# A change to a kernel

A Trainium2 kernel in raw Bass. Each change is traced through the code before it is run; then its result is given, and at the end why.

## The inputs

From the reference program:

~~~python
kernel_name = 'mk_gnn_ffn_d1_gnn_r8_443c77'
~~~

The reference program's inputs, by name, type and shape:

~~~text
x: float32 [6250, 256]
src: int32 [100000]
dst: int32 [100000]
L0_gnn_W: float32 [256, 256]
L0_gnn_a_src: float32 [8, 32]
L0_gnn_a_dst: float32 [8, 32]
L0_gnn_bias: float32 [256]
L0_ffn_W1: float32 [256, 1024]
L0_ffn_b1: float32 [1024]
L0_ffn_Wg: float32 [1024, 8]
L0_ffn_bg: float32 [8]
L0_ffn_Wd: float32 [8, 1024, 256]
L0_ffn_bd: float32 [8, 256]
~~~

## The kernel

This version passes the check below. Parts that the changes do not touch are left out, as marked.

~~~python
from contextlib import ExitStack
import numpy as np
import concourse.bass as bass
# ... lines 4 to 9 stand in the diff
AX = mybir.AxisListType
P = 128
NODES, EDGES, F = 6250, 100000, 256
HEADS, CH = 8, 32
HID, EXPERTS = 1024, 8
SLOPE, EPS = 0.2, 1e-5
NODE_TILES = -(-NODES // P)
GROUP = 4
GROUPS = -(-NODE_TILES // GROUP)
TILES = GROUPS * GROUP
LAST = NODES - (NODE_TILES - 1) * P
EDGE_TILES = -(-EDGES // P)
PAIRS = EDGE_TILES + NODE_TILES - 1
BATCH = 8
# ... lines 24 to 26 left out
RING = 4
BANKS = 4
# ... lines 29 to 35 stand in the diff
SORTED = SORTED_TILES * P
SPREAD = 40.0
HUGE = 3e38
GUARD = 1e-16 * float(np.exp(-SPREAD))
class Steps:
    def __init__(self, eng, sem):
        self.eng, self.sem, self.n = eng, sem, 0
    def then(self, ins):
        self.n += 1
        ins.then_inc(self.sem, 1)
        self.eng.wait_ge(self.sem, self.n)
def build(nc, x, src, dst, W, a_src, a_dst, bias, W1, b1, Wg, bg, Wd, bd, out):
    ctx = ExitStack()
    with ctx:
        def dram(name, shape, dt=F32):
            return nc.dram_tensor(name, shape, dt, kind="Internal").ap()
        def sb(name, shape, dt=F32):
            return ctx.enter_context(nc.sbuf_tensor(name, shape, dt))
        m = Shared()
# ... lines 55 to 64 stand in the diff
        m.iota_p = sb("iota_p", [P, 1])
        m.stats = sb("stats", [P, TILES, 6])
# ... lines 67 to 96 stand in the diff
def scope(nc):
    ctx = ExitStack()
    sem = lambda name: ctx.enter_context(nc.semaphore(name))
    sb = lambda name, shape, dt=F32: ctx.enter_context(nc.sbuf_tensor(name, shape, dt))
    ps = lambda name, shape=(P, 512): ctx.enter_context(nc.psum_tensor(name, list(shape), F32))
    return ctx, sem, sb, ps
# ... lines 103 to 119 left out
    ctx, sem, sb, ps = scope(nc)
# ... lines 121 to 138 left out
        first = sb("first", [P, PAIR_COLS])
# ... lines 140 to 143 left out
        bank = [ps(f"tab{k}") for k in range(8)]
        s_fill, s_pad, s_edges, s_last = sem("fill"), sem("pads_stored"), sem("edges_stored"), sem("lasts_loaded")
# ... lines 146 to 149 left out
        block = ctx.enter_context(nc.Block())
        @block.sync
        def _(sp):
            sp.dma_start(m.src_d[0:EDGES].rearrange("(a b) -> a b", a=16), src.rearrange("(a b) -> a b", a=16)).then_inc(s_edges, 16)
            sp.dma_start(m.dst_d[0:EDGES].rearrange("(a b) -> a b", a=16), dst.rearrange("(a b) -> a b", a=16)).then_inc(s_edges, 16)
            n = (EDGE_TILES - 1) * P
            with nc.allow_non_contiguous_dma(reason="the last destination of every full edge tile"):
                sp.dma_start(last_i[0:1, :], dst[0:n].rearrange("(t e) -> t e", e=P)[:, P - 1:P].rearrange("t a -> a t")).then_inc(s_last, 16)
            sp.wait_ge(s_fill, 2)
            sp.dma_start(m.src_d[EDGES:].rearrange("(a b) -> a b", b=PADC), pad_src[:, :]).then_inc(s_pad, 16)
            sp.dma_start(m.dst_d[EDGES:].rearrange("(a b) -> a b", b=PADC), pad_dst[:, :]).then_inc(s_pad, 16)
# ... lines 161 to 227 left out
def project(nc, m, x, W, a_src, a_dst):
    ctx, sem, sb, ps = scope(nc)
    with ctx:
# ... lines 231 to 234 left out
        wt = sb("wt", [P, KF, F + 2 * HEADS])
        xn = sb("xn", [P, GROUP, F])
        xt = sb("xt", [P, GROUP, F])
# ... lines 238 to 243 left out
        low = [ps(f"pt{k}") for k in range(4)]
        high = [ps(f"pm{k}") for k in range(4)]
# ... lines 246 to 248 left out
        s_xn, s_xfree, s_t, s_xt, s_mm, s_h = sem("xn_ready"), sem("xn_free"), sem("xn_transposed"), sem("xt_ready"), sem("h_done"), sem("h_kept")
        s_rows, s_ext, s_extT, s_extd, s_extb = (sem("rows_stored"), sem("extremes_ready"), sem("extremes_turned"),
            sem("extremes_diagonal"), sem("extremes_everywhere"))
        block = ctx.enter_context(nc.Block())
        @block.sync
        def _(sp):
            sp.wait_ge(s_xz, 1)
            full = (NODE_TILES - 1)
            for t0 in range(0, full, 12):
                sp.dma_start(m.xres[:, t0:t0 + 12, :], x[t0 * P:(t0 + 12) * P, :].rearrange("(t p) c -> p t c", p=P)).then_inc(s_x, 16)
            sp.dma_start(m.xres[0:LAST, full, :], x[full * P:, :]).then_inc(s_x, 16)
            with sp.Fori(0, GROUPS) as g:
                sp.wait_ge(s_h, (g + 1) * GROUP)
                sp.dma_start(m.rows_d[bass.ds(g * GROUP * P, GROUP * P), :].rearrange("(t p) c -> p t c", p=P),
                             m.acc[:, bass.ds(g * GROUP, GROUP), :]).then_inc(s_rows, 16)
        @block.gpsimd
        def _(g):
            g.memset(m.xres[:, NODE_TILES - 1:, :], 0.0).then_inc(s_xz, 1)
# ... lines 267 to 279 left out
        def _(v):
# ... lines 281 to 286 left out
            for k in range(KF):
                for n in range(2):
                    h0 = n * HEADS + k * (P // CH)
                    last = v.tensor_scalar(a_blk[:, k, h0:h0 + P // CH], head4[:, :], a_col[:, k, n:n + 1], None, ALU.mult)
# ... lines 291 to 298 stand in the diff
            v.sem_inc(s_var, 1)
            v.wait_ge(s_sd, 1)
            chain.then(v.reciprocal(m.rstd[:, :], m.rstd[:, :]))
            with v.Fori(0, GROUPS) as g:
                for k in range(GROUP):
                    t = g * GROUP + k
                    v.tensor_scalar(xn[:, k, :], m.xres[:, bass.ds(t, 1), :].squeeze(1), m.mean[:, bass.ds(t, 1)],
                                    m.rstd[:, bass.ds(t, 1)], ALU.subtract, ALU.mult).then_inc(s_xn, 1)
                for k in range(GROUP):
                    t = g * GROUP + k
                    v.wait_ge(s_mm, t + 1)
# ... lines 310 to 316 stand in the diff
            v.wait_ge(s_extT, 1)
            chain.then(v.tensor_reduce(ext_c[:, :], low[0][0:2 * HEADS, 0:P], axis=AX.X, op=ALU.max))
            v.tensor_scalar(ext_d[:, :], m.ident[0:2 * HEADS, 0:2 * HEADS], ext_c[:, 0:1], None, ALU.mult).then_inc(s_extd, 1)
            v.wait_ge(s_extb, 1)
            chain.then(v.tensor_copy(ext_b[:, :], low[1][:, 0:2 * HEADS]))
            dst_s, shift = m.score_t[:, :, 0:HEADS], m.score_t[:, :, HEADS:]
# ... lines 323 to 355 left out
def exact_bounds(nc, m):
    ctx, sem, sb, ps = scope(nc)
    with ctx:
        best = sb("best", [P, TILES, HEADS])
        idx1 = sb("idx1", [P, 1], I32)
        row1 = sb("row1", [P, ROW])
        hot1 = sb("hot1", [P, P])
        off1 = sb("off1", [P, P])
        held = sb("held", [P, HEADS, P])
        top = sb("top", [P, HEADS])
        bank = [ps(f"held_t{k}") for k in range(2)]
        s_i, s_r, s_held, s_t, s_c, s_b = sem("pair_idx_ready"), sem("pair_rows"), sem("held_ready"), sem("held_turned"), sem("pair_step"), sem("dve_step")
        STEPS = 4
        block = ctx.enter_context(nc.Block())
# ... lines 370 to 374 left out
        def _(g):
            with when_wide(g, mybir.EngineType.Pool):
                with g.Fori(0, PAIRS) as p:
                    g.wait_ge(s_i, p + 1)
                    g.nop(nofuse=True)
                    g.indirect_dma_start(out=row1[:, :], out_offset=None, in_=m.rows_d,
                                         in_offset=bass.IndirectOffsetOnAxis(ap=idx1[:, 0:1], axis=0)).then_inc(s_r, 16)
            g.nop(nofuse=True)
        @block.vector
# ... lines 384 to 390 stand in the diff
                    v.wait_ge(s_c, p * STEPS + 1)
                    v.tensor_scalar(off1[:, :], hot1[:, :], HUGE, HUGE, ALU.mult, ALU.subtract).then_inc(s_c, 1)
# ... lines 393 to 399 stand in the diff
                        skip_runtime_bounds_check_because="counts at most 48 turns")[1][0]
                    v.wait_ge(s_t, p + 1)
# ... lines 402 to 413 left out
        def _(pe):
            with when_wide(pe, mybir.EngineType.PE):
                with pe.Fori(0, PAIRS) as p:
                    pe.wait_ge(s_held, p + 1)
                    for h in range(HEADS):
                        last = pe.transpose(bank[h // 4][:, (h % 4) * P:(h % 4 + 1) * P], held[:, h, :], m.ident[:, :])
                    last.then_inc(s_t, 1)
            pe.nop(nofuse=True)
def own_edges(nc, m):
    ctx, sem, sb, ps = scope(nc)
    with ctx:
        own = sb("own", [P, TILES, HEADS])
        rest_b = sb("rest_b", [P, TILES, 2 * HEADS])
        s_chain, s_own, s_ownx = sem("dve_step"), sem("own_ready"), sem("own_exp")
        block = ctx.enter_context(nc.Block())
# ... lines 429 to 435 stand in the diff
            rest = rest_b[:, :, :]
            chain.then(v.tensor_copy(m.score_s[:, 0, :, :], m.score_t[:, :, :]))
            chain.then(v.tensor_tensor(rest, m.score_t[:, :, :], m.score_s[:, 0, :, :], ALU.subtract))
            chain.then(v.tensor_copy(m.score_s[:, 1, :, :], rest))
# ... lines 440 to 451 stand in the diff
        idx = sb("idx", [P, RING, BATCH], I32)
        rows = sb("rows", [P, RING, BATCH, ROW])
        msg = sb("msg", [P, 2, BATCH, ROW])
        hot = sb("hot", [P, 4, BATCH, P])
        hot_t = sb("hot_t", [P, 2, BATCH, P], BF16)
        dst_z = sb("dst_z", [P, 4, BATCH, 2 * HEADS])
# ... lines 458 to 463 left out
        s_dst, s_dz, s_z, s_e, s_msg = sem("dst_scores_ready"), sem("dst_scores_kept"), sem("z_ready"), sem("exp_ready"), sem("msg_ready")
        s_sum, s_acc, s_step = sem("sums_ready"), sem("sums_added"), sem("dve_step")
        block = ctx.enter_context(nc.Block())
# ... lines 467 to 476 left out
        def _(sp):
            pass
        @block.gpsimd
        def _(g):
            def gather(b, r, n):
                h = r % RING
                g.wait_ge(s_idx, b + 1)
                g.nop(nofuse=True)
                for k in range(BATCH):
                    g.indirect_dma_start(out=rows[:, h, k, :], out_offset=None, in_=m.rows_d,
                                         in_offset=bass.IndirectOffsetOnAxis(ap=idx[:, h, k:k + 1], axis=0)).then_inc(s_rows[h], 16)
            all_batches(g, gather)
        @block.scalar
        def _(a):
# ... lines 491 to 498 left out
            def keep_scores(b, r):
                a.wait_ge(s_dst, b + 1)
# ... lines 501 to 507 stand in the diff
            a.sem_inc(s_free, RING)
# ... lines 509 to 515 left out
        def _(v):
            def make_hot(b, r, ks=(0, BATCH)):
                n = ks[1] - ks[0]
                col = m.rel_t[:, bass.ds(b * BATCH + ks[0], n)]
                v.tensor_tensor(hot[:, r % 4, ks[0]:ks[1], :], m.iota[:, 0:P].unsqueeze(1).broadcast_to([P, n, P]),
                                col.unsqueeze(2).broadcast_to([P, n, P]), ALU.is_equal).then_inc(s_hot, 1)
            def add_sum(b, k, node):
# ... lines 523 to 525 left out
                a = m.acc[:, bass.ds(node, 1), :].squeeze(1)
# ... lines 527 to 542 stand in the diff
                v.scalar_tensor_tensor(zz, zz, SLOPE, zz, ALU.mult, ALU.max).then_inc(s_step, 1)
                if not first:
                    add_sum(b - 1, 5, last4[1])
                v.wait_ge(s_step, 2 * b + 2)
                v.tensor_tensor(zz, zz, dst_z[:, r % 4, :, HEADS:], ALU.subtract).then_inc(s_z, 1)
# ... lines 548 to 612 left out
def finish_attention(nc, m, bias):
    ctx, sem, sb, ps = scope(nc)
    with ctx:
        den = sb("den", [P, TILES, HEADS])
        bias_b = sb("bias_b", [P, F])
        s_bias, s_chain, s_var, s_sd = sem("bias_loaded"), sem("dve_step"), sem("variance_ready"), sem("deviation_ready")
        block = ctx.enter_context(nc.Block())
        @block.sync
        def _(sp):
            sp.dma_start(bias_b[:, :], bias.partition_broadcast(P)).then_inc(s_bias, 16)
        @block.scalar
        def _(a):
            a.wait_ge(s_var, 1)
            a.activation(m.rstd[:, :], m.rstd[:, :], ACT.Sqrt).then_inc(s_sd, 1)
# ... lines 627 to 634 stand in the diff
            chain.then(v.tensor_tensor(m.xres[:, :, :], m.xres[:, :, :], a, ALU.add))
# ... lines 636 to 638 left out
            v.sem_inc(s_var, 1)
# ... lines 640 to 642 left out
        def _(g):
            pass
        @block.tensor
        def _(pe):
            pass
def route(nc, m, W1, b1, Wg, bg):
    ctx, sem, sb, ps = scope(nc)
    with ctx:
# ... lines 651 to 657 stand in the diff
        before = sb("before", [P, TILES, EXPERTS])
        tot = sb("tot", [P, TILES, EXPERTS])
# ... lines 660 to 662 left out
        tok_i = sb("tok_i", [P, TILES], I32)
# ... lines 664 to 668 left out
        base = sb("base", [P, EXPERTS])
# ... lines 670 to 706 stand in the diff
        def _(a):
            a.wait_ge(s_w1, 32)
            with a.Fori(0, GROUPS) as g:
                for k in range(KH):
                    a.wait_ge(s_hid, g * KH + k + 1)
                    a.activation(ht[:, k, :], hid[k % 4][:, :], ACT.Gelu, bias=m.b1c[:, k:k + 1]).then_inc(s_ht, 1)
            a.wait_ge(s_max, 1)
            a.activation(logit[:, :, :], logit[:, :, :], ACT.Exp).then_inc(s_exp, 1)
        @block.vector
        def _(v):
            chain = Steps(v, s_chain)
# ... lines 718 to 736 stand in the diff
            chain.then(v.tensor_reduce(seen[:, :], logit[:, :, :], axis=AX.X, op=ALU.max))
            wide = seen[:, :].unsqueeze(2).broadcast_to([P, TILES, EXPERTS])
            v.tensor_tensor(logit[:, :, :], logit[:, :, :], wide, ALU.subtract).then_inc(s_max, 1)
            v.wait_ge(s_exp, 1)
# ... lines 741 to 749 stand in the diff
            for e in range(EXPERTS):
# ... lines 751 to 753 left out
            v.tensor_tensor(onehot[:, :, :], onehot[:, :, :], valid[:, :].unsqueeze(2).broadcast_to([P, TILES, EXPERTS]), ALU.mult).then_inc(s_oh, 1)
# ... lines 755 to 761 stand in the diff
                v.tensor_copy(run[1 - n][:, 0:s, :], run[n][:, 0:s, :])
                chain.then(v.tensor_tensor(run[1 - n][:, s:, :], run[n][:, s:, :], run[n][:, 0:TILES - s, :], ALU.add))
                n, s = 1 - n, 2 * s
            count = run[n][:, TILES - 1, :]
# ... lines 766 to 778 left out
            chain.then(v.tensor_tensor(before[:, :, :], before[:, :, :], tot[:, :, :], ALU.subtract))
# ... lines 780 to 934 stand in the diff
    import numpy as _np
# ... lines 936 to 940 left out
    for name in _INS:
        a = _np.ascontiguousarray(inputs[name])
        arrays[f"in_{name}_dram"] = a
        args.append(nc.dram_tensor(f"in_{name}_dram", a.shape, _mybir.dt.from_np(a.dtype), kind="ExternalInput").ap())
    args.append(nc.dram_tensor("out_dram", (NODES, F), F32, kind="ExternalOutput").ap())
# ... lines 946 to 948 left out
~~~

## The check

Each version is built for the chip and then run in the instruction-level simulator with its race detector on. The run must end, and the outputs must be finite and agree with the reference within bounds. A version can fail by a data race, a semaphore race, a deadlock, NaN or inf, wrong values, a read of memory that it has not written, or a refusal by the build. The simulator fills memory that was never written with NaN and refuses most reads of bytes that still belong to an earlier tile.

## Change 1, to the kernel above

~~~diff
--- before.py
+++ after.py
@@ -4,6 +4,7 @@
 from concourse import mybir
 F32 = mybir.dt.float32
 BF16 = mybir.dt.bfloat16
+F32R = mybir.dt.float32r
 I32 = mybir.dt.int32
 ALU = mybir.AluOpType
 ACT = mybir.ActivationFunctionType
@@ -29,7 +30,11 @@
 PARTS = 3
 PAIR_COLS = -(-(BATCHES + 3) * BATCH // P)
 PAIR_PAD = PAIR_COLS * P
-ROW = F + HEADS
+ROW = HEADS + F
+PROB, TOKEN = ROW + F, ROW + F + 1
+REC = ROW + F + 2
+SREC = REC - HEADS
+PAD_TOKEN = 1 << 14
 PAD_DST = 16384
 KF, KH = F // P, HID // P
 SORTED_TILES = (NODES + EXPERTS * (P - 1)) // P
@@ -55,10 +60,7 @@
         m.rows_d = dram("rows_d", (TILES * P, ROW))
         m.src_d = dram("src_d", (PAIR_PAD * P,), I32)
         m.dst_d = dram("dst_d", (PAIR_PAD * P,), I32)
-        m.sorted_d = dram("sorted_d", (SORTED, F))
-        m.y_d = dram("y_d", (SORTED, F))
-        m.xres = sb("xres", [P, TILES, F])
-        m.acc = sb("acc", [P, TILES, ROW])
+        m.sorted_d = dram("sorted_d", (SORTED, SREC))
         m.ident = sb("ident", [P, P])
         m.ones = sb("ones", [P, P])
         m.iota = sb("iota", [P, PAIR_PAD])
@@ -67,30 +69,30 @@
         m.mean = sb("mean", [P, TILES])
         m.rstd = sb("rstd", [P, TILES])
         m.tmp = sb("tmp", [P, TILES])
-        with ExitStack() as edge:
-            def esb(name, shape, dt=F32):
-                return edge.enter_context(nc.sbuf_tensor(name, shape, dt))
-            m.idx_t = esb("idx_t", [P, PAIR_PAD], I32)
-            m.rel_t = esb("rel_t", [P, PAIR_PAD])
-            m.node_t = esb("node_t", [1, PAIR_PAD], I32)
-            m.score_t = esb("score_t", [P, TILES, 2 * HEADS])
-            m.score_s = esb("score_s", [P, PARTS, TILES, 2 * HEADS], BF16)
-            pair_tables(nc, m, src, dst)
-            m.wide = esb("wide", [1, 1], I32)
-            project(nc, m, x, W, a_src, a_dst)
-            exact_bounds(nc, m)
-            own_edges(nc, m)
-            gather_edges(nc, m)
-        finish_attention(nc, m, bias)
-        m.w1 = sb("w1", [P, KF, HID])
         m.b1c = sb("b1c", [P, KH])
-        m.prob = sb("prob", [P, TILES])
-        m.pos = sb("pos", [P, TILES], I32)
         m.eid = sb("eid", [1, SORTED_TILES], I32)
-        if DEBUG:
-            dump(nc, m, out)
-            return
-        route(nc, m, W1, b1, Wg, bg)
+        with ExitStack() as records:
+            m.big = records.enter_context(nc.sbuf_tensor("big", [P, TILES, REC], F32, side="right"))
+            m.acc = m.big[:, :, 0:ROW]
+            m.xres = m.big[:, :, ROW:ROW + F]
+            with ExitStack() as edge:
+                def esb(name, shape, dt=F32):
+                    return edge.enter_context(nc.sbuf_tensor(name, shape, dt))
+                m.idx_t = esb("idx_t", [P, PAIR_PAD], I32)
+                m.rel_t = esb("rel_t", [P, PAIR_PAD])
+                m.node_t = esb("node_t", [1, PAIR_PAD], I32)
+                m.score_t = esb("score_t", [P, TILES, 2 * HEADS])
+                m.score_s = esb("score_s", [P, PARTS, TILES, 2 * HEADS], BF16)
+                m.wide = esb("wide", [1, 1], I32)
+                pair_tables(nc, m, src, dst)
+                project(nc, m, x, W, a_src, a_dst)
+                exact_bounds(nc, m)
+                own_edges(nc, m)
+                gather_edges(nc, m)
+            finish_attention(nc, m, bias)
+            m.w1h = sb("w1h", [P, KF, HID], F32R)
+            m.w1l = sb("w1l", [P, KF, HID], F32R)
+            route(nc, m, W1, b1, Wg, bg)
         experts(nc, m, Wd, bd, out)
 class Shared:
     pass
@@ -291,8 +293,9 @@
             last.then_inc(s_blk, 1)
             v.wait_ge(s_wa, 1)
             for k in range(KF):
-                v.tensor_copy(wt[:, k, 0:F], low[k][:, 0:F])
-                last = v.tensor_copy(wt[:, k, F:], low[2 + k][:, 0:2 * HEADS])
+                v.tensor_copy(wt[:, k, HEADS:ROW], low[k][:, 0:F])
+                v.tensor_copy(wt[:, k, 0:HEADS], low[2 + k][:, 0:HEADS])
+                last = v.tensor_copy(wt[:, k, ROW:], low[2 + k][:, HEADS:2 * HEADS])
             last.then_inc(s_wtc, 1)
             v.wait_ge(s_x, 80)
             layer_stats(v, m, chain)
@@ -310,7 +313,7 @@
                     v.tensor_copy(m.acc[:, bass.ds(t, 1), :].squeeze(1), high[k][:, 0:ROW])
                     v.tensor_copy(m.score_t[:, bass.ds(t, 1), 0:HEADS].squeeze(1), high[k][:, ROW:ROW + HEADS]).then_inc(s_h, 1)
             v.wait_ge(s_h, TILES)
-            as_h = m.acc[:, :, F:ROW].rearrange("p t h -> p h t")
+            as_h = m.acc[:, :, 0:HEADS].rearrange("p t h -> p h t")
             v.tensor_reduce(ext[:, 0:HEADS], as_h, axis=AX.X, op=ALU.max)
             chain.then(v.tensor_reduce(ext[:, HEADS:], as_h, axis=AX.X, op=ALU.min))
             v.tensor_scalar(ext[:, HEADS:], ext[:, HEADS:], -1.0, None, ALU.mult).then_inc(s_ext, 1)
@@ -384,7 +387,7 @@
         def _(v):
             with when_wide(v, mybir.EngineType.DVE):
                 chain = Steps(v, s_b)
-                chain.then(v.tensor_copy(best[:, :, :], m.acc[:, :, F:ROW]))
+                chain.then(v.tensor_copy(best[:, :, :], m.acc[:, :, 0:HEADS]))
                 with v.Fori(0, PAIRS) as p:
                     v.tensor_copy(idx1[:, :], m.idx_t[:, bass.ds(p, 1)]).then_inc(s_i, 1)
                     v.tensor_scalar(hot1[:, :], m.iota[:, 0:P], m.rel_t[:, bass.ds(p, 1)], None, ALU.is_equal).then_inc(s_c, 1)
@@ -393,7 +396,7 @@
                     v.wait_ge(s_c, p * STEPS + 2)
                     v.wait_ge(s_r, 16 * p + 16)
                     for h in range(HEADS):
-                        last = v.scalar_tensor_tensor(held[:, h, :], hot1[:, :], row1[:, F + h:F + h + 1], off1[:, :], ALU.mult, ALU.add)
+                        last = v.scalar_tensor_tensor(held[:, h, :], hot1[:, :], row1[:, h:h + 1], off1[:, :], ALU.mult, ALU.add)
                     last.then_inc(s_held, 1)
                     node = nc.values_load_multi_w_load_instructions(
                         m.node_t[0:1, bass.ds(p, 1)], engines=(mybir.EngineType.DVE,), min_val=0, max_val=NODE_TILES - 1,
@@ -429,7 +432,7 @@
         @block.scalar
         def _(a):
             a.wait_ge(s_own, 1)
-            a.activation(m.acc[:, :, F:ROW], own[:, :, :], ACT.Exp).then_inc(s_ownx, 1)
+            a.activation(m.acc[:, :, 0:HEADS], own[:, :, :], ACT.Exp).then_inc(s_ownx, 1)
         @block.vector
         def _(v):
             chain = Steps(v, s_chain)
@@ -440,12 +443,12 @@
             chain.then(v.tensor_tensor(rest, rest, m.score_s[:, 1, :, :], ALU.subtract))
             chain.then(v.tensor_copy(m.score_s[:, 2, :, :], rest))
             dst_s, shift = m.score_t[:, :, 0:HEADS], m.score_t[:, :, HEADS:]
-            chain.then(v.tensor_tensor(own[:, :, :], dst_s, m.acc[:, :, F:ROW], ALU.add))
+            chain.then(v.tensor_tensor(own[:, :, :], dst_s, m.acc[:, :, 0:HEADS], ALU.add))
             chain.then(v.scalar_tensor_tensor(own[:, :, :], own[:, :, :], SLOPE, own[:, :, :], ALU.mult, ALU.max))
             v.tensor_tensor(own[:, :, :], own[:, :, :], shift, ALU.subtract).then_inc(s_own, 1)
             v.wait_ge(s_ownx, 1)
-            hh = m.acc[:, :, 0:F].rearrange("p t (h c) -> p t h c", h=HEADS)
-            chain.then(v.tensor_tensor(hh, hh, m.acc[:, :, F:ROW].unsqueeze(3).broadcast_to([P, TILES, HEADS, CH]), ALU.mult))
+            hh = m.acc[:, :, HEADS:ROW].rearrange("p t (h c) -> p t h c", h=HEADS)
+            chain.then(v.tensor_tensor(hh, hh, m.acc[:, :, 0:HEADS].unsqueeze(3).broadcast_to([P, TILES, HEADS, CH]), ALU.mult))
 def gather_edges(nc, m):
     ctx, sem, sb, ps = scope(nc)
     with ctx:
@@ -501,7 +504,7 @@
                 a.activation(dst_z[:, r % 4, :, :], dsts[:, 0:BATCH * 2 * HEADS].rearrange("p (k c) -> p k c", k=BATCH), ACT.Copy).then_inc(s_dz, 1)
             def batch(b, r, n):
                 a.wait_ge(s_z, b + 1)
-                a.activation(msg[:, r % 2, :, F:ROW], z[:, r % 2, :, :], ACT.Exp).then_inc(s_e, 1)
+                a.activation(msg[:, r % 2, :, 0:HEADS], z[:, r % 2, :, :], ACT.Exp).then_inc(s_e, 1)
                 give_idx(b + RING - 1, r + RING - 1)
                 turned(b + 2, r + 2)
                 keep_scores(b + 1, r + 1)
@@ -527,16 +530,16 @@
                 v.tensor_tensor(a, a, sums[k % BANKS][:, 0:ROW], ALU.add).then_inc(s_acc, 1)
             def messages(b, r, q):
                 h = r % 2
-                v.tensor_tensor(msg[:, h, q:q + 2, 0:F].rearrange("p k (h c) -> p k h c", h=HEADS),
-                                rows[:, r % RING, q:q + 2, 0:F].rearrange("p k (h c) -> p k h c", h=HEADS),
-                                msg[:, h, q:q + 2, F:ROW].unsqueeze(3).broadcast_to([P, 2, HEADS, CH]), ALU.mult).then_inc(s_msg, 1)
+                v.tensor_tensor(msg[:, h, q:q + 2, HEADS:ROW].rearrange("p k (h c) -> p k h c", h=HEADS),
+                                rows[:, r % RING, q:q + 2, HEADS:ROW].rearrange("p k (h c) -> p k h c", h=HEADS),
+                                msg[:, h, q:q + 2, 0:HEADS].unsqueeze(3).broadcast_to([P, 2, HEADS, CH]), ALU.mult).then_inc(s_msg, 1)
             def batch(b, r, n, first=False):
                 h = r % 2
                 zz = z[:, h, :, :]
                 last4 = None if first else node_tiles(mybir.EngineType.DVE, b * BATCH - 4, 4)
                 v.wait_ge(s_rows[r % RING], 16 * BATCH * (n + 1))
                 v.wait_ge(s_dz, b + 1)
-                v.tensor_tensor(zz, rows[:, r % RING, :, F:ROW], dst_z[:, r % 4, :, 0:HEADS], ALU.add).then_inc(s_step, 1)
+                v.tensor_tensor(zz, rows[:, r % RING, :, 0:HEADS], dst_z[:, r % 4, :, 0:HEADS], ALU.add).then_inc(s_step, 1)
                 if not first:
                     add_sum(b - 1, 4, last4[0])
                 v.wait_ge(s_step, 2 * b + 1)
@@ -627,8 +630,8 @@
         @block.vector
         def _(v):
             chain = Steps(v, s_chain)
-            a = m.acc[:, :, 0:F]
-            chain.then(v.tensor_scalar(den[:, :, :], m.acc[:, :, F:ROW], GUARD, None, ALU.add))
+            a = m.acc[:, :, HEADS:ROW]
+            chain.then(v.tensor_scalar(den[:, :, :], m.acc[:, :, 0:HEADS], GUARD, None, ALU.add))
             chain.then(v.reciprocal(den[:, :, :], den[:, :, :]))
             ah = a.rearrange("p t (h c) -> p t h c", h=HEADS)
             chain.then(v.tensor_tensor(ah, ah, den[:, :, :].unsqueeze(3).broadcast_to([P, TILES, HEADS, CH]), ALU.mult))
@@ -651,7 +654,12 @@
         wg = sb("wg", [P, KH, EXPERTS])
         bg_b = sb("bg_b", [P, EXPERTS])
         xn = sb("xn2", [P, GROUP, F])
-        xt = sb("xt2", [P, KF, GROUP * P])
+        w1 = sb("w1", [P, KF, HID])
+        xh = sb("xh2", [P, KF, GROUP * P], F32R)
+        xl = sb("xl2", [P, KF, GROUP * P], F32R)
+        gate_s = sb("gate_s", [EXPERTS, GROUP * P])
+        prob = sb("prob", [P, TILES])
+        pos = sb("pos", [P, TILES], I32)
         ht = sb("ht", [P, KH, GROUP * P])
         logit = sb("logit", [P, TILES, EXPERTS])
         onehot = sb("onehot", [P, TILES, EXPERTS])
@@ -670,37 +678,40 @@
         ends = sb("ends", [1, SORTED_TILES, EXPERTS])
         eid_f = sb("eid_f", [1, SORTED_TILES])
         pos_f = sb("pos_f", [P, TILES])
-        zeros = sb("zeros", [P, F])
+        zeros = sb("zeros", [P, SREC])
         turned = [ps(f"turned{k}") for k in range(KF)]
         hid = [ps(f"hid{k}") for k in range(4)]
         gate = ps("gate")
-        totals = ps("totals")
+        gate_t = ps("gate_t")
         s_w1, s_wg, s_zero, s_zeroed, s_tok = sem("w1_loaded"), sem("wg_loaded"), sem("zeros_made"), sem("sorted_zeroed"), sem("token_ids")
-        s_xn, s_t, s_xt, s_hid, s_ht, s_gate, s_kept = (sem("xn_ready"), sem("xn_turned"), sem("xt_ready"), sem("hidden_done"),
-            sem("gelu_done"), sem("gates_done"), sem("gates_kept"))
+        s_xn, s_t, s_xt, s_hid, s_ht, s_gate, s_kept, s_gt, s_gback = (sem("xn_ready"), sem("xn_turned"), sem("xt_ready"), sem("hidden_done"),
+            sem("gelu_done"), sem("gates_done"), sem("gates_kept"), sem("gates_out"), sem("gates_turned"))
+        s_wsplit, s_split, s_fill = sem("w1_split"), sem("high_parts"), sem("fill_number")
         s_chain, s_max, s_exp, s_oh, s_cnt, s_pos, s_scat = (sem("dve_step"), sem("max_taken"), sem("exp_done"), sem("onehot_ready"),
             sem("counted"), sem("places_ready"), sem("tokens_sorted"))
         block = ctx.enter_context(nc.Block())
         @block.sync
         def _(sp):
-            sp.dma_start(m.w1[:, :, :], W1.rearrange("(k p) c -> p k c", p=P)).then_inc(s_w1, 16)
+            sp.dma_start(w1[:, :, :], W1.rearrange("(k p) c -> p k c", p=P)).then_inc(s_w1, 16)
             with nc.allow_non_contiguous_dma(reason="a bias over the partitions"):
                 sp.dma_start(m.b1c[:, :], b1.rearrange("(k p) -> p k", p=P)).then_inc(s_w1, 16)
             sp.dma_start(wg[:, :, :], Wg.rearrange("(k p) c -> p k c", p=P)).then_inc(s_wg, 16)
             sp.dma_start(bg_b[:, :], bg.partition_broadcast(P)).then_inc(s_wg, 16)
-            sp.wait_ge(s_zero, 1)
+            sp.wait_ge(s_fill, 1)
             sp.dma_start(m.sorted_d.rearrange("(t p) c -> p t c", p=P),
-                         zeros[:, :].unsqueeze(1).broadcast_to([P, SORTED_TILES, F])).then_inc(s_zeroed, 16)
+                         zeros[:, :].unsqueeze(1).broadcast_to([P, SORTED_TILES, SREC])).then_inc(s_zeroed, 16)
         @block.gpsimd
         def _(g):
             g.memset(zeros[:, :], 0.0).then_inc(s_zero, 1)
+            g.wait_ge(s_zero, 1)
+            g.memset(zeros[:, SREC - 1:].bitcast(I32), PAD_TOKEN).then_inc(s_fill, 1)
             g.iota(tok_i[:, :], [[P, TILES]], base=0, channel_multiplier=1).then_inc(s_tok, 1)
             g.wait_ge(s_zeroed, 16)
             g.wait_ge(s_pos, 1)
             for t in range(NODE_TILES):
                 n = P if t < NODE_TILES - 1 else LAST
-                g.indirect_dma_start(out=m.sorted_d, out_offset=bass.IndirectOffsetOnAxis(ap=m.pos[0:n, t:t + 1], axis=0),
-                                     in_=m.acc[0:n, t, 0:F], in_offset=None).then_inc(s_scat, 16)
+                g.indirect_dma_start(out=m.sorted_d, out_offset=bass.IndirectOffsetOnAxis(ap=pos[0:n, t:t + 1], axis=0),
+                                     in_=m.big[0:n, t, HEADS:REC], in_offset=None).then_inc(s_scat, 16)
             g.wait_ge(s_scat, 16 * NODE_TILES)
             g.nop(nofuse=True)
         @block.scalar
@@ -718,19 +729,46 @@
             def normal(to, t):
                 return v.tensor_scalar(to, m.xres[:, bass.ds(t, 1), :].squeeze(1),
                                        m.mean[:, bass.ds(t, 1)], m.rstd[:, bass.ds(t, 1)], ALU.subtract, ALU.mult)
-            with v.Fori(0, GROUPS) as g:
-                for k in range(GROUP):
-                    t = g * GROUP + k
-                    last = normal(xn[:, k, :], t)
+            def normals(g):
+                for k in range(GROUP):
+                    last = normal(xn[:, k, :], g * GROUP + k)
                 last.then_inc(s_xn, 1)
                 for k in range(GROUP):
-                    normal(m.acc[:, bass.ds(g * GROUP + k, 1), 0:F].squeeze(1), g * GROUP + k)
+                    normal(m.acc[:, bass.ds(g * GROUP + k, 1), HEADS:ROW].squeeze(1), g * GROUP + k)
+            def split_x(g):
                 v.wait_ge(s_t, g + 1)
                 for f in range(KF):
-                    last = v.tensor_copy(xt[:, f, :], turned[f][:, :])
+                    v.tensor_copy(xh[:, f, :], turned[f][:, :]).then_inc(s_split, 1)
+                v.wait_ge(s_split, 2 * g + 4)
+                for f in range(KF):
+                    last = v.tensor_tensor(xl[:, f, :], turned[f][:, :], xh[:, f, :].bitcast(F32), ALU.subtract)
                 last.then_inc(s_xt, 1)
+            def keep_gates(g):
+                v.wait_ge(s_gback, g + 1)
+                v.tensor_copy(logit[:, bass.ds(g * GROUP, GROUP), :], gate_t[:, 0:GROUP * EXPERTS].rearrange("p (t e) -> p t e", e=EXPERTS)).then_inc(s_kept, 1)
+            def group(g, first=False, last=False):
+                if not last:
+                    normals(g + 1)
+                if not first:
+                    keep_gates(g - 1)
+                if not last:
+                    split_x(g + 1)
                 v.wait_ge(s_gate, g + 1)
-                v.tensor_copy(logit[:, bass.ds(g * GROUP, GROUP), :], gate[:, 0:GROUP * EXPERTS].rearrange("p (t e) -> p t e", e=EXPERTS)).then_inc(s_kept, 1)
+                v.tensor_copy(gate_s[:, :], gate[0:EXPERTS, :]).then_inc(s_gt, 1)
+            v.wait_ge(s_w1, 32)
+            for f in range(KF):
+                v.tensor_copy(m.w1h[:, f, :], w1[:, f, :]).then_inc(s_split, 1)
+            v.wait_ge(s_split, 2)
+            for f in range(KF):
+                last = v.tensor_tensor(m.w1l[:, f, :], w1[:, f, :], m.w1h[:, f, :].bitcast(F32), ALU.subtract)
+            last.then_inc(s_wsplit, 1)
+            normals(0)
+            split_x(0)
+            group(0, first=True)
+            with v.Fori(1, GROUPS - 1) as g:
+                group(g)
+            group(GROUPS - 1, last=True)
+            keep_gates(GROUPS - 1)
             v.wait_ge(s_kept, GROUPS)
             v.wait_ge(s_wg, 32)
             chain.then(v.tensor_tensor(logit[:, :, :], logit[:, :, :], bg_b[:, :].unsqueeze(1).broadcast_to([P, TILES, EXPERTS]), ALU.add))
@@ -741,9 +779,11 @@
             chain.then(v.tensor_reduce(seen[:, :], logit[:, :, :], axis=AX.X, op=ALU.add))
             chain.then(v.reciprocal(seen[:, :], seen[:, :]))
             chain.then(v.tensor_tensor(logit[:, :, :], logit[:, :, :], wide, ALU.mult))
-            chain.then(v.tensor_reduce(m.prob[:, :], logit[:, :, :], axis=AX.X, op=ALU.max))
-            chain.then(v.tensor_tensor(logit[:, :, :], logit[:, :, :], m.prob[:, :].unsqueeze(2).broadcast_to([P, TILES, EXPERTS]), ALU.is_ge))
+            chain.then(v.tensor_reduce(prob[:, :], logit[:, :, :], axis=AX.X, op=ALU.max))
+            chain.then(v.tensor_tensor(logit[:, :, :], logit[:, :, :], prob[:, :].unsqueeze(2).broadcast_to([P, TILES, EXPERTS]), ALU.is_ge))
             v.wait_ge(s_tok, 1)
+            v.tensor_copy(m.big[:, :, PROB:PROB + 1], prob[:, :].unsqueeze(2))
+            chain.then(v.tensor_copy(m.big[:, :, TOKEN:TOKEN + 1].bitcast(I32), tok_i[:, :].unsqueeze(2)))
             chain.then(v.tensor_copy(valid[:, :], tok_i[:, :]))
             chain.then(v.tensor_scalar(valid[:, :], valid[:, :], float(NODES), None, ALU.is_lt))
             chain.then(v.memset(seen[:, :], 0.0))
@@ -755,7 +795,7 @@
             v.wait_ge(s_cnt, 1)
             flat = lambda b: b[:, :, :].rearrange("p t e -> p (t e)")
             v.tensor_copy(flat(before), turned[0][:, 0:TILES * EXPERTS])
-            chain.then(v.tensor_copy(flat(tot), totals[:, 0:TILES * EXPERTS]))
+            chain.then(v.tensor_copy(flat(tot), turned[1][:, 0:TILES * EXPERTS]))
             chain.then(v.tensor_copy(flat(run[0]), flat(tot)))
             n, s = 0, 1
             while s < TILES:
@@ -780,155 +820,196 @@
             chain.then(v.tensor_tensor(before[:, :, :], before[:, :, :], base[:, :].unsqueeze(1).broadcast_to([P, TILES, EXPERTS]), ALU.add))
             chain.then(v.tensor_tensor(before[:, :, :], before[:, :, :], onehot[:, :, :], ALU.mult))
             chain.then(v.tensor_reduce(pos_f[:, :], before[:, :, :], axis=AX.X, op=ALU.add))
-            v.tensor_copy(m.pos[:, :], pos_f[:, :]).then_inc(s_pos, 1)
+            v.tensor_copy(pos[:, :], pos_f[:, :]).then_inc(s_pos, 1)
             chain.then(v.tensor_tensor(ends[:, :, :], m.iota[0:1, 0:SORTED_TILES].unsqueeze(2).broadcast_to([1, SORTED_TILES, EXPERTS]),
                                        cum[c][0:1, :].unsqueeze(1).broadcast_to([1, SORTED_TILES, EXPERTS]), ALU.is_ge))
             chain.then(v.tensor_reduce(eid_f[:, :], ends[:, :, :], axis=AX.X, op=ALU.add))
             chain.then(v.tensor_scalar(m.eid[:, :], eid_f[:, :], float(EXPERTS - 1), None, ALU.min))
         @block.tensor
         def _(pe):
-            pe.wait_ge(s_w1, 32)
-            pe.wait_ge(s_wg, 32)
-            pe.sem_inc(s_ht, 4)
-            with pe.Fori(0, GROUPS) as g:
+            def turn_x(g):
                 pe.wait_ge(s_xn, g + 1)
                 for k in range(GROUP):
                     for f in range(KF):
                         last = pe.transpose(turned[f][:, k * P:(k + 1) * P], xn[:, k, f * P:(f + 1) * P], m.ident[:, :])
                 last.then_inc(s_t, 1)
+            def turn_gates(g):
+                pe.wait_ge(s_gt, g + 1)
+                pe.nop(nofuse=True)
+                for k in range(GROUP):
+                    last = pe.transpose(gate_t[:, k * EXPERTS:(k + 1) * EXPERTS], gate_s[:, k * P:(k + 1) * P], m.ident[0:EXPERTS, 0:EXPERTS])
+                last.then_inc(s_gback, 1)
+            def group(g, first=False, last=False):
                 pe.wait_ge(s_xt, g + 1)
                 for k in range(KH):
                     pe.wait_ge(s_ht, g * KH + k + 1)
-                    for f in range(KF):
-                        last = pe.matmul(hid[k % 4][:, :], m.w1[:, f, k * P:(k + 1) * P], xt[:, f, :], start=(f == 0), stop=(f == KF - 1))
-                    last.then_inc(s_hid, 1)
-                pe.wait_ge(s_ht, (g + 1) * KH + 4)
-                for k in range(GROUP):
-                    for f in range(KH):
-                        last = pe.matmul(gate[:, k * EXPERTS:(k + 1) * EXPERTS], ht[:, f, k * P:(k + 1) * P], wg[:, f, :], start=(f == 0), stop=(f == KH - 1))
-                last.then_inc(s_gate, 1)
+                    hidden_chunk(pe, m, hid[k % 4], xh, xl, k).then_inc(s_hid, 1)
+                    if k == 1 and not first:
+                        turn_gates(g - 1)
+                if not last:
+                    turn_x(g + 1)
+                for f in range(KH):
+                    pe.wait_ge(s_ht, g * KH + f + 5)
+                    done = pe.matmul(gate[0:EXPERTS, :], wg[:, f, :], ht[:, f, :], start=(f == 0), stop=(f == KH - 1))
+                done.then_inc(s_gate, 1)
+            pe.wait_ge(s_wsplit, 1)
+            pe.wait_ge(s_wg, 32)
+            pe.sem_inc(s_ht, 4)
+            turn_x(0)
+            group(0, first=True)
+            with pe.Fori(1, GROUPS - 1) as g:
+                group(g)
+            group(GROUPS - 1, last=True)
+            turn_gates(GROUPS - 1)
             pe.wait_ge(s_oh, 1)
             oh = onehot[:, :, :].rearrange("p t e -> p (t e)")
             pe.matmul(turned[0][:, 0:TILES * EXPERTS], upper[:, :], oh, start=True, stop=True)
-            pe.matmul(totals[:, 0:TILES * EXPERTS], m.ones[:, :], oh, start=True, stop=True).then_inc(s_cnt, 1)
+            pe.matmul(turned[1][:, 0:TILES * EXPERTS], m.ones[:, :], oh, start=True, stop=True).then_inc(s_cnt, 1)
+def hidden_chunk(pe, m, bank, xh, xl, k):
+    passes = [(w, x, f) for f in range(KF) for w, x in ((m.w1h, xh), (m.w1h, xl), (m.w1l, xh))]
+    for n, (w, x, f) in enumerate(passes):
+        done = pe.matmul(bank[:, :], w[:, f, k * P:(k + 1) * P], x[:, f, :], start=(n == 0), stop=(n == len(passes) - 1))
+    return done
 def experts(nc, m, Wd, bd, out):
     ctx, sem, sb, ps = scope(nc)
     with ctx:
-        wd = sb("wd", [P, EXPERTS, KH, F])
-        bd_r = sb("bd_r", [1, EXPERTS, F])
-        flat, at = m.acc[:, :, :].rearrange("p t c -> p (t c)"), 0
-        views = []
-        for a, b, c in ((2, GROUP, F), (2, GROUP, F), (1, KF, GROUP * P), (1, KH, GROUP * P)):
-            views.append(flat[:, at:at + a * b * c].rearrange("p (a b c) -> p a b c", a=a, b=b))
-            at += a * b * c
-        xs, yb, xt, ht = views[0], views[1], views[2].squeeze(1), views[3].squeeze(1)
+        wdh = sb("wdh", [P, EXPERTS, KH, F], F32R)
+        wdl = sb("wdl", [P, EXPERTS, KH, F], F32R)
+        bd_b = sb("bd_b", [P, EXPERTS, F])
+        rec = sb("rec", [P, 2, GROUP, SREC])
+        wraw = rec[:, :, :, :].rearrange("p a b c -> p (a b c)")[:, 0:2 * KH * F].rearrange("p (a k c) -> p a k c", a=2, k=KH)
+        xh = sb("xh3", [P, KF, GROUP * P], F32R)
+        xl = sb("xl3", [P, KF, GROUP * P], F32R)
+        hh = sb("hh", [P, 2, GROUP * P], F32R)
+        hl = sb("hl", [P, 2, GROUP * P], F32R)
+        hf = sb("hf", [P, 2, GROUP * P])
+        res = sb("res", [P, 2, GROUP, F])
         turned = [ps(f"xturned{k}") for k in range(KF)]
-        hid = [ps(f"xhid{k}") for k in range(4)]
-        ybank = [ps(f"ybank{k}") for k in range(2)]
-        s_wd, s_bd, s_xs, s_t, s_xt = sem("wd_loaded"), sem("bd_loaded"), [sem(f"tokens_loaded{k}") for k in range(2)], sem("tokens_turned"), sem("xt_ready")
-        s_hid, s_ht, s_y, s_yk, s_ys = sem("hidden_done"), sem("gelu_done"), sem("y_done"), sem("y_kept"), [sem(f"y_stored{k}") for k in range(2)]
-        s_back, s_out, s_fin = sem("y_back"), sem("out_ready"), sem("out_stored")
+        hid = [ps(f"xhid{k}") for k in range(2)]
+        ybank = [ps(f"ybank{k}") for k in range(GROUP)]
+        s_raw, s_wh, s_wl, s_bd = [sem(f"wd_loaded{k}") for k in range(2)], sem("wd_high"), sem("wd_low"), sem("bd_loaded")
+        s_rec, s_t, s_xh, s_xt = [sem(f"tokens_loaded{k}") for k in range(2)], sem("tokens_turned"), sem("x_high"), sem("x_split")
+        s_hid, s_ht, s_hl = sem("hidden_done"), sem("gelu_done"), sem("gelu_low")
+        s_y, s_biased, s_res, s_out = sem("y_done"), sem("y_biased"), sem("result_ready"), [sem(f"results_stored{k}") for k in range(2)]
         block = ctx.enter_context(nc.Block())
         SG = SORTED_TILES // GROUP // 2
-        def rows(table, g):
-            return table[bass.ds(g * GROUP * P, GROUP * P), :].rearrange("(t p) c -> p t c", p=P)
+        def group_experts(engine, g):
+            return nc.values_load_multi_w_load_instructions(
+                m.eid[0:1, bass.ds(g * GROUP, GROUP)], engines=(engine,), min_val=0, max_val=EXPERTS - 1,
+                skip_runtime_bounds_check_because="the smaller of a count and 7")[1]
         @block.sync
         def _(sp):
-            sp.dma_start(bd_r[:, :, :], bd.unsqueeze(0)).then_inc(s_bd, 16)
-            sp.sem_inc(s_t, 2)
+            for e in range(EXPERTS):
+                if e >= 2:
+                    sp.wait_ge(s_wl, e - 1)
+                sp.dma_start(wraw[:, e % 2, :, :], Wd[e].rearrange("(k p) c -> p k c", p=P)).then_inc(s_raw[e % 2], 16)
+            sp.dma_start(bd_b[:, :, :], bd.partition_broadcast(P)).then_inc(s_bd, 16)
+            sp.wait_ge(s_wl, EXPERTS)
             for h in range(2):
-                sp.dma_start(xs[:, h, :, :], m.sorted_d[h * GROUP * P:(h + 1) * GROUP * P, :].rearrange("(t p) c -> p t c", p=P)).then_inc(s_xs[h], 16)
-            for e in range(EXPERTS):
-                sp.dma_start(wd[:, e, :, :], Wd[e].rearrange("(k p) c -> p k c", p=P)).then_inc(s_wd, 16)
+                sp.dma_start(rec[:, h, :, :], m.sorted_d[h * GROUP * P:(h + 1) * GROUP * P, :].rearrange("(t p) c -> p t c", p=P)).then_inc(s_rec[h], 16)
             with sp.Fori(1, SG) as i:
                 for h in range(2):
-                    sp.wait_ge(s_t, 2 * i + h + 1)
-                    sp.dma_start(xs[:, h, :, :], rows(m.sorted_d, 2 * i + h)).then_inc(s_xs[h], 16)
-            for g in range(GROUPS - 1):
-                sp.wait_ge(s_out, (g + 1) * GROUP)
-                sp.dma_start(out[g * GROUP * P:(g + 1) * GROUP * P, :].rearrange("(t p) c -> p t c", p=P),
-                             m.xres[:, g * GROUP:(g + 1) * GROUP, :]).then_inc(s_fin, 16)
-            sp.wait_ge(s_out, NODE_TILES)
-            sp.dma_start(out[(NODE_TILES - 1) * P:, :], m.xres[0:LAST, NODE_TILES - 1, :]).then_inc(s_fin, 16)
-            sp.wait_ge(s_fin, 16 * GROUPS)
+                    sp.wait_ge(s_out[h], 16 * GROUP * i)
+                    sp.dma_start(rec[:, h, :, :], m.sorted_d[bass.ds((2 * i + h) * GROUP * P, GROUP * P), :].rearrange("(t p) c -> p t c", p=P)).then_inc(s_rec[h], 16)
+            for h in range(2):
+                sp.wait_ge(s_out[h], 16 * GROUP * SG)
         @block.gpsimd
         def _(g):
-            for h in range(2):
-                g.wait_ge(s_ys[h], 16 * (SG + 1))
-            for t in range(NODE_TILES):
-                n = P if t < NODE_TILES - 1 else LAST
-                g.indirect_dma_start(out=m.acc[0:n, t, 0:F], out_offset=None, in_=m.y_d,
-                                     in_offset=bass.IndirectOffsetOnAxis(ap=m.pos[0:n, t:t + 1], axis=0)).then_inc(s_back, 16)
+            with g.Fori(0, SG) as i:
+                for h in range(2):
+                    for k in range(GROUP):
+                        g.wait_ge(s_res, (2 * i + h) * GROUP + k + 1 + GROUP)
+                        g.nop(nofuse=True)
+                        g.indirect_dma_start(out=out, out_offset=bass.IndirectOffsetOnAxis(ap=rec[:, h, k, SREC - 1:].bitcast(I32), axis=0),
+                                             in_=res[:, h, k, :], in_offset=None, bounds_check=NODES - 1, oob_is_err=False).then_inc(s_out[h], 16)
         @block.scalar
         def _(a):
+            for e in range(EXPERTS):
+                a.wait_ge(s_raw[e % 2], 16 * (e // 2 + 1))
+                a.activation(wdh[:, e, :, :], wraw[:, e % 2, :, :], ACT.Copy).then_inc(s_wh, 1)
             with a.Fori(0, SG) as i:
                 for h in range(2):
                     g = 2 * i + h
                     for k in range(KH):
                         a.wait_ge(s_hid, g * KH + k + 1)
-                        a.activation(ht[:, k, :], hid[k % 4][:, :], ACT.Gelu, bias=m.b1c[:, k:k + 1]).then_inc(s_ht, 1)
-                    a.wait_ge(s_yk, (g + 1) * GROUP + 2)
-                    a.dma_start(rows(m.y_d, g), yb[:, h, :, :]).then_inc(s_ys[h], 16)
+                        a.wait_ge(s_hl, g * KH + k + 1)
+                        a.activation(hh[:, k % 2, :], hid[k % 2][:, :], ACT.Gelu, bias=m.b1c[:, k:k + 1])
+                        a.activation(hf[:, k % 2, :], hid[k % 2][:, :], ACT.Gelu, bias=m.b1c[:, k:k + 1]).then_inc(s_ht, 1)
         @block.vector
         def _(v):
+            def split_x(g):
+                v.wait_ge(s_t, g + 1)
+                for f in range(KF):
+                    last = v.tensor_copy(xh[:, f, :], turned[f][:, :])
+                last.then_inc(s_xh, 1)
+                v.wait_ge(s_xh, g + 1)
+                for f in range(KF):
+                    last = v.tensor_tensor(xl[:, f, :], turned[f][:, :], xh[:, f, :].bitcast(F32), ALU.subtract)
+                last.then_inc(s_xt, 1)
+            def group(g, h, last=False):
+                expert = group_experts(mybir.EngineType.DVE, g)
+                for k in range(KH):
+                    v.wait_ge(s_ht, g * KH + k + 3)
+                    v.tensor_tensor(hl[:, k % 2, :], hf[:, k % 2, :], hh[:, k % 2, :].bitcast(F32), ALU.subtract).then_inc(s_hl, 1)
+                if not last:
+                    split_x(g + 1)
+                for k in range(GROUP):
+                    v.wait_ge(s_y, g * GROUP + k + 1)
+                    v.tensor_tensor(res[:, h, k, :], ybank[k][:, 0:F], bd_b[:, bass.ds(expert[k], 1), :].squeeze(1), ALU.add).then_inc(s_biased, 1)
+                for k in range(GROUP):
+                    v.wait_ge(s_biased, g * GROUP + k + 1)
+                    v.scalar_tensor_tensor(res[:, h, k, :], res[:, h, k, :], rec[:, h, k, 2 * F:2 * F + 1],
+                                           rec[:, h, k, F:2 * F], ALU.mult, ALU.add).then_inc(s_res, 1)
+            v.wait_ge(s_bd, 16)
+            for e in range(EXPERTS):
+                v.wait_ge(s_wh, e + 1)
+                v.tensor_tensor(wdl[:, e, :, :], wraw[:, e % 2, :, :], wdh[:, e, :, :].bitcast(F32), ALU.subtract).then_inc(s_wl, 1)
+            v.sem_inc(s_hl, 2)
+            split_x(0)
+            with v.Fori(0, SG - 1) as i:
+                for h in range(2):
+                    group(2 * i + h, h)
             for h in range(2):
-                v.sem_inc(s_ys[h], 16)
-            with v.Fori(0, SG) as i:
-                for h in range(2):
-                    g = 2 * i + h
-                    v.wait_ge(s_t, g + 3)
-                    for f in range(KF):
-                        last = v.tensor_copy(xt[:, f, :], turned[f][:, :])
-                    last.then_inc(s_xt, 1)
-                    v.wait_ge(s_ys[h], 16 * (i + 1))
-                    for k in range(GROUP):
-                        v.wait_ge(s_y, g * GROUP + k + 1)
-                        v.tensor_copy(yb[:, h, k, :], ybank[k % 2][:, 0:F]).then_inc(s_yk, 1)
-            v.wait_ge(s_back, 16 * NODE_TILES)
-            for t in range(NODE_TILES):
-                n = P if t < NODE_TILES - 1 else LAST
-                v.scalar_tensor_tensor(m.xres[0:n, t, :], m.acc[0:n, t, 0:F], m.prob[0:n, t:t + 1], m.xres[0:n, t, :], ALU.mult, ALU.add).then_inc(s_out, 1)
+                group(2 * SG - 2 + h, h, last=(h == 1))
         @block.tensor
         def _(pe):
-            pe.sem_inc(s_ht, 4)
-            pe.sem_inc(s_yk, 2)
-            pe.wait_ge(s_bd, 16)
-            pe.wait_ge(s_wd, 16 * EXPERTS)
-            with pe.Fori(0, SG) as i:
+            def turn_x(g, h, i):
+                pe.wait_ge(s_rec[h], 16 * (i + 1))
+                for k in range(GROUP):
+                    for f in range(KF):
+                        last = pe.transpose(turned[f][:, k * P:(k + 1) * P], rec[:, h, k, f * P:(f + 1) * P], m.ident[:, :])
+                last.then_inc(s_t, 1)
+            def group(g, h, i, last=False):
+                expert = group_experts(mybir.EngineType.PE, g)
+                def down(k):
+                    pe.wait_ge(s_hl, g * KH + k + 3)
+                    for t in range(GROUP):
+                        if k == 0:
+                            pe.wait_ge(s_res, g * GROUP + t + 1)
+                        y, cols = ybank[t][:, 0:F], slice(t * P, (t + 1) * P)
+                        high, low = (w[:, bass.ds(expert[t], 1), k, :].squeeze(1) for w in (wdh, wdl))
+                        pe.matmul(y, hh[:, k % 2, cols], high, start=(k == 0), stop=False)
+                        pe.matmul(y, hh[:, k % 2, cols], low, start=False, stop=False)
+                        done = pe.matmul(y, hl[:, k % 2, cols], high, start=False, stop=(k == KH - 1))
+                        if k == KH - 1:
+                            done.then_inc(s_y, 1)
+                pe.wait_ge(s_xt, g + 1)
+                for k in range(KH):
+                    pe.wait_ge(s_ht, g * KH + k + 1)
+                    hidden_chunk(pe, m, hid[k % 2], xh, xl, k).then_inc(s_hid, 1)
+                    if k > 0:
+                        down(k - 1)
+                if not last:
+                    turn_x(g + 1, 1 - h, i + h)
+                down(KH - 1)
+            pe.sem_inc(s_ht, 2)
+            pe.sem_inc(s_res, GROUP)
+            turn_x(0, 0, 0)
+            with pe.Fori(0, SG - 1) as i:
                 for h in range(2):
-                    g = 2 * i + h
-                    pe.wait_ge(s_xs[h], 16 * (i + 1))
-                    for k in range(GROUP):
-                        for f in range(KF):
-                            last = pe.transpose(turned[f][:, k * P:(k + 1) * P], xs[:, h, k, f * P:(f + 1) * P], m.ident[:, :])
-                    last.then_inc(s_t, 1)
-                    pe.wait_ge(s_xt, g + 1)
-                    for k in range(KH):
-                        pe.wait_ge(s_ht, g * KH + k + 1)
-                        for f in range(KF):
-                            last = pe.matmul(hid[k % 4][:, :], m.w1[:, f, k * P:(k + 1) * P], xt[:, f, :], start=(f == 0), stop=(f == KF - 1))
-                        last.then_inc(s_hid, 1)
-                    _, expert = nc.values_load_multi_w_load_instructions(
-                        m.eid[0:1, bass.ds(g * GROUP, GROUP)], engines=(mybir.EngineType.PE,), min_val=0, max_val=EXPERTS - 1,
-                        skip_runtime_bounds_check_because="the smaller of a count and 7")
-                    pe.wait_ge(s_ht, (g + 1) * KH + 4)
-                    for k in range(GROUP):
-                        pe.wait_ge(s_yk, g * GROUP + k + 1)
-                        for f in range(KH):
-                            pe.matmul(ybank[k % 2][:, 0:F], ht[:, f, k * P:(k + 1) * P], wd[:, bass.ds(expert[k], 1), f, :].squeeze(1), start=(f == 0), stop=False)
-                        pe.matmul(ybank[k % 2][:, 0:F], m.ones[0:1, :], bd_r[0:1, bass.ds(expert[k], 1), :].squeeze(1), start=False, stop=True).then_inc(s_y, 1)
-DEBUG = False
-def dump(nc, m, out):
-    ctx, sem, sb, ps = scope(nc)
-    with ctx:
-        s = sem("out_stored")
-        block = ctx.enter_context(nc.Block())
-        @block.sync
-        def _(sp):
-            full = NODE_TILES - 1
-            sp.dma_start(out[0:full * P, :].rearrange("(t p) c -> p t c", p=P), m.xres[:, 0:full, :]).then_inc(s, 16)
-            sp.dma_start(out[full * P:, :], m.xres[0:LAST, full, :]).then_inc(s, 16)
-            sp.wait_ge(s, 32)
+                    group(2 * i + h, h, i)
+            for h in range(2):
+                group(2 * SG - 2 + h, h, SG - 1, last=(h == 1))
 _INS = ['x', 'src', 'dst', 'L0_gnn_W', 'L0_gnn_a_src', 'L0_gnn_a_dst', 'L0_gnn_bias', 'L0_ffn_W1', 'L0_ffn_b1', 'L0_ffn_Wg',
         'L0_ffn_bg', 'L0_ffn_Wd', 'L0_ffn_bd']
 def kernel(**inputs):
~~~

### Trace

1. Hunks in order.
- Constants: F32R added; ROW is now heads first (264); PROB=520, TOKEN=521, REC=522, SREC=514, PAD_TOKEN=16384.
- build: acc and xres become views of `m.big`, taken from the right side; y_d and the dump go; `wide` is allocated earlier; w1h/w1l follow attention.
- project, exact_bounds, own_edges, gather_edges, finish_attention: heads at 0:8, features at 8:264.
- route: W1 and x are split in two, gates are computed transposed, the group loop is pipelined, prob and token go into `big`, whole records are scattered.
- experts: rewritten. Wd is split, records load into `rec`, results go out by indirect scatter.

2. Column layout. wt receives `low[2 + k][:, 0:HEADS]` at 0:8, features at 8:264, and `wt[:, k, ROW:]` (8 columns) from `HEADS:2 * HEADS`. So `high[k][:, 0:ROW]` is source scores then h, and ROW:ROW+8 is target scores. The printed readers agree: `as_h`, `row1[:, h:h + 1]`, `rows[..., 0:HEADS]`, msg exponentials at 0:HEADS, den from 0:HEADS, `a = m.acc[:, :, HEADS:ROW]`. The lines left out in gather_edges cannot be judged; add_sum moves 0:ROW whole, so the order survives.

3. Space. big is 52·522·4 = 108576 bytes, against 53248+54912 = 108160 before.
- Shared rest: ident 512, ones 512, iota 3584, iota_p at most 32, stats 1248, three 208s, b1c 32, eid 224, about 6768.
- experts: wdh and wdl 131072, bd_b 8192, rec 16448, xh and xl 8192, hh/hl/hf 12288, res 8192, w1h/w1l 16384: 200768. With the shared part, 207536.
- gather_edges: 108576 + 6768 + edge tables 19104 + printed buffers 73344 (idx 128, rows 33792, msg 16896, hot 16384, hot_t 4096, dst_z 2048) = 207792, plus unprinted z (about 512), 208304. The passing version needs 672 less in this scope.
The Trainium skill's SBUF page gives about 208 KiB. Both fit on the printed sizes, by about 5,300 and about 4,500. PSUM is 2+4+1+1 = 8 banks in route and 2+2+4 = 8 in experts.

4. Could w1h land on live bytes? The edge stack has closed when w1h is taken; big lies on the other side and is released only after route. Pool ends route with `g.wait_ge(s_scat, 16 * NODE_TILES)`, so the scatters have left big before wdl reuses those bytes.

5. Records. Scatter source `m.big[0:n, t, HEADS:REC]` is 514 words: normalised x, residual x, prob, token. DVE writes normalised x for all 52 tiles through normals(0..12), prob and token after `s_tok`, and pos last with `s_pos`. The experts indices 0:F, F:2F, 2F and SREC-1 match. Padding rows come from zeros, where Pool waits s_zero before writing the token word and sp waits s_fill. Token 16384 exceeds `NODES - 1`, and `oob_is_err=False` accepts that. All 6250 real tokens have a record, so out is fully written.

6. Route pipeline. s_split: W1 gives 2; split_x(0) waits 4; g=6 waits 16, after 2+14 increments; g=12 waits 28. normals(g+1) overwrites xn only after split_x(g) waited `s_t, g + 1`. split_x(g+1) overwrites xh after s_t ≥ g+2, and turn_x(g+1) is issued behind every hidden chunk of g. The skill's TensorE page has matmuls complete in program order, so those reads are over. turned is rewritten after PE waited s_xt ≥ g+1.

7. Gates. Output `gate[0:EXPERTS, :]` is 8 by 512, one bank. Chunk f waits g·8+f+5, which is four preset plus gelu f. ht is overwritten for g+1 only after s_hid of the next group, behind all gate matmuls. turn_gates(g-1) in group g waits s_gt ≥ g, which frees gate. DVE rewrites gate_s after keep_gates(g-1) saw s_gback ≥ g. Cycle? DVE at g=1 waits s_gback 1; PE sends it after chunk 1 of group 1, needing only s_xt ≥ 2, given in group(0). At g=12 no turn_x follows, and the trailing turn_gates waits s_gt 13, which DVE gives. No cycle.

8. Wd load. wraw needs 4096 words of rec's 4112. Slot e%2 is reloaded after s_wl ≥ e-1: e=2 needs 1, e=7 needs 6, the subtract of expert 5. ACT's read precedes that subtract through s_wh. rec is loaded after s_wl ≥ 8. PE waits on neither weight semaphore; does it read early? turn_x(0) waits s_rec, issued after s_wl 8, so both halves are written.

9. Hidden chain, j = 8g+k. Chunk j waits s_ht ≥ j+1, two of them preset, so gelu j-2 has emptied hid[j%2]. ACT waits s_hid j+1 and s_hl j+1: chunk j is behind down(j-2), freeing hh, and subtract j-2 has read hf. DVE waits s_ht j+3, so gelu j has run. down waits s_hl j+3. At j=0, s_hl ≥ 1 is met by DVE's preset of 2; at j=55 the waits are 56, 56, 58, 58, all reached.

10. Results. ybank[t] restarts after s_res ≥ 4g+t+1, four preset. Each bank holds one accumulation group, started once at k=0 and stopped at k=7, so no second start clears it. Pool waits 4g+k+5, result k of group g; at g=13, k=3 that is 60 = 4+56. Its increments cannot come from DVE without PE's preset, since DVE needs PE's s_y first.

11. Reuse of res and rec. DVE never waits s_out; does it overwrite res[h] under a scatter? For g+2, PE's turn_x needs a record load that sp issued after s_out[h] ≥ 64·(i+1), and DVE's s_y of g+2 follows. The first writes are ordered. Final sp waits are 448 on each side, equal to 16·4·7. turn_x(g+1, 1-h, i+h): g=11 gives half 0, value 16·7, and seven loads arrive.

12. Deadlock in experts. DVE in group g waits s_t ≥ g+2 before the bias adds; PE sends turn_x(g+1) before down(7), needing scatters of g-1. Those need DVE's group g-1, whose s_y came before PE entered group g. It advances.

13. Legality. Every matmul in hidden_chunk and down has both operands F32R, written as F32R by DVE or ACT. PSUM outputs are fp32, with 512 or 256 columns. Pool touches no PSUM. The dropped low·low product is tiny. How many registers the dynamic `expert[t]` offsets take is not printed; four values per group were also loaded before.

14. Forecast: no failing line found. The riskiest new access is the rewrite of res and rec under Pool's scatters, closed by `sp.wait_ge(s_out[h], 16 * GROUP * i)`. Remaining doubt: register use, F32R rules and the omitted lines.

Verdict before the run: it passes the check (chance of passing: 79 in 100).

### Result

The version deadlocked.

~~~text
DeadlockException: Deadlock detected!
simulate(): machine quiescent with 27 timeline(s) still parked — deadlock:
  core 0 I-4347: parked on SemWait { wait: SyncWait { sync_type: semaphore, id: 195, ant_name: Some("wd_low"), wait_mode: sem_ge_imm, wait_value: Some(1), wait_reg: None }, receive_overhead_ns: 0 }
  core 0 I-4411: parked on SemWait { wait: SyncWait { sync_type: semaphore, id: 207, ant_name: Some("result_ready"), wait_mode: sem_ge_reg, wait_value: None, wait_reg: Some("Pool_tmp_4408") }, receive_overhead_ns: 8 }
  core 0 I-4477: parked on SemWait { wait: SyncWait { sync_type: semaphore, id: 192, ant_name: Some("wd_loaded0"), wait_mode: sem_ge_imm, wait_value: Some(32), wait_reg: None }, receive_overhead_ns: 8 }
  core 0 I-4602: parked on SemWait { wait: SyncWait { sync_type: semaphore, id: 196, ant_name: Some("bd_loaded"), wait_mode: sem_ge_imm, wait_value: Some(16), wait_reg: None }, receive_overhead_ns: 11 }
  core 0 I-4987: parked on SemWait { wait: SyncWait { sync_type: semaphore, id: 197, ant_name: Some("tokens_loaded0"), wait_mode: sem_ge_imm, wait_value: Some(16), wait_reg: None }, receive_overhead_ns: 29 }
[cut]
~~~

## Trying a fix

The message, cut after five waits, shows a ring between SP and DVE. In experts, SP loads `Wd[0]` and `Wd[1]`, then at e=2 waits `wd_low` ≥ 1. Only DVE's first subtract raises that count, but DVE stands before its loop at `bd_loaded` ≥ 16. SP issues the `bd_b` load only after all eight weight loads, so neither moves. The others follow: ACT wants `wd_loaded0` ≥ 32, the load of e=2; PE wants `tokens_loaded0`; Pool wants `result_ready`. The change's added line `v.wait_ge(s_bd, 16)` set it off. A repair can let the first subtract run before the bias load is required. Loading `bd_b` first would also do; moving the wait behind the subtracts leaves the load order alone and still precedes every read of `bd_b`.

~~~diff
--- before.py
+++ after.py
@@ -961,8 +961,8 @@
                     v.scalar_tensor_tensor(res[:, h, k, :], res[:, h, k, :], rec[:, h, k, 2 * F:2 * F + 1],
                                            rec[:, h, k, F:2 * F], ALU.mult, ALU.add).then_inc(s_res, 1)
-            v.wait_ge(s_bd, 16)
             for e in range(EXPERTS):
                 v.wait_ge(s_wh, e + 1)
                 v.tensor_tensor(wdl[:, e, :, :], wraw[:, e % 2, :, :], wdh[:, e, :, :].bitcast(F32), ALU.subtract).then_inc(s_wl, 1)
+            v.wait_ge(s_bd, 16)
             v.sem_inc(s_hl, 2)
             split_x(0)
~~~

The subtracts now need only `s_wh`, so `s_wl` reaches 6 for the load of e=7, SP then issues the bias load, and DVE's moved wait is met. The first read of `bd_b` lies in `group`, behind that wait. No count or buffer changes. The remaining risk is a fault that the deadlock hid: the group loop of experts has not run yet, nor have the split products' values been compared. Its printed waits recount without a gap. Chance of passing: 85 in 100.

The patched version passed the check.

The run confirms that moving the wait frees the start of `experts`, and that the group loop and the split products then pass; the patched version was not run on a chip. The patch cures the fault and gives up no part of the change; `split_x(0)` still stands behind the bias wait, as it did before the patch, though `bd_b` is first read later. The sync queue is another place: the `bd_b` load could precede the weight loop.

## Why change 1 failed

The deciding rule shows in the messages: an unmet wait in an engine's stream blocks everything behind it. Before the change the bias load stood first on its queue, and no Wd load waited for a consumer, since each expert had its own slot in `wd`. The Trainium skill's hang page lists an unsatisfiable set of semaphore waits among kernel-level causes, so a chip would hang too; not run there.

The trace in hindsight. Step 8 went wrong. It traced the Wd load through `s_wh` and `s_wl`, and closed with "both halves are written". It took for granted that VectorE reaches its split loop, and never quoted `v.wait_ge(s_bd, 16)`, the line directly above. No step looks for who raises `s_bd` or where; step 12 looked for deadlock only between groups, so its "It advances" did not hold for this version. Reading the sync body from the top beside VectorE's first wait would have shown the ring.

Step 10 holds, its sentence on the preset included: TensorE's first `down` waits for `s_res` before it sends any `s_y`, so without the preset of 4 VectorE could never raise `s_res`. Step 9 ran the hidden chain to 55, but SG is 7, so 14 groups of 8 chunks give j up to 111; the waits there are 112, 112, 114, 114 and are still reached. Step 7's "needing only s_xt ≥ 2" leaves out waits: `turn_gates(0)` also needs `s_gt` ≥ 1, which VectorE raises at the end of `group(0)`, and the chunks need `s_ht`. No cycle follows from them.

To carry over. When a change adds a load loop throttled by a consumer's semaphore, list, for each increment that the loop waits for, the waits that the consumer executes before it. Check that what meets them does not stand, on that queue or through another engine, behind the loop's wait for that same increment. If it does, issue it earlier or on another queue, or move the consumer's wait behind the increment.
